# A change to a kernel

A Trainium2 kernel in raw Bass. Each change is traced through the code before it is run; then its result is given, and at the end why.

## The inputs

From the reference program:

~~~python
kernel_name = 'mk_conv_attn_hybrid_d2_conv_nchw512_59d656'
~~~

The reference program's inputs, by name, type and shape:

~~~text
x: float32 [8, 512, 32, 32]
L0_conv_gn_w: float32 [512]
L0_conv_gn_b: float32 [512]
L0_conv_w_qkv: float32 [1536, 512]
L0_conv_b_qkv: float32 [1536]
L0_conv_w_proj: float32 [512, 512]
L0_conv_b_proj: float32 [512]
L1_attn_W_qkv: float32 [1536, 512]
L1_attn_b_qkv: float32 [1536]
L1_attn_W_out: float32 [512, 512]
L1_attn_b_out: float32 [512]
L1_ffn_qidx: int32 [512, 512]
L1_ffn_scales: float32 [4096]
L1_ffn_W: float32 [512, 512]
~~~

## The kernel

This version passes the check below. Parts that the changes do not touch are left out, as marked.

~~~python
from contextlib import ExitStack
import concourse.bass as bass
from concourse import mybir
F32 = mybir.dt.float32
F32R = mybir.dt.float32r
I32 = mybir.dt.int32
ALU = mybir.AluOpType
ACT = mybir.ActivationFunctionType
AX_X = mybir.AxisListType.X
P = 128
B, C, L = 8, 512, 1024
CH = C // P
HEADS = 8
HD = C // HEADS
PAIRS = HEADS // 2
HALF = 512
SC = L // P
UNITS = PAIRS * SC
# ... lines 19 to 21 left out
HI, LO = 0, 1
SPLITS = ((HI, HI), (HI, LO), (LO, HI))
NF4 = (-1.0, -0.6961928009986877, -0.5250730514526367, -0.39491748809814453, -0.28444138169288635,
# ... lines 25 to 27 left out
QK_ORDER = [("Q", 0, 0), ("K", 0, 0), ("Q", 0, 1), ("K", 0, 1), ("K", 1, 0), ("Q", 1, 0), ("Q", 1, 1), ("K", 1, 1),
            ("Q", 2, 0), ("K", 2, 0), ("Q", 2, 1), ("K", 2, 1), ("Q", 3, 0), ("K", 3, 0), ("Q", 3, 1), ("K", 3, 1)]
def QK(kind, pair, half, rel=0):
    return ("QK", rel, QK_ORDER.index((kind, pair, half)))
def V(s, rel=0):
# ... lines 33 to 35 left out
WHOLE = (0, 1)
FILL = {
# ... lines 38 to 41 left out
    4: [(QK("K", 1, 0), WHOLE), (H(2), WHOLE)],
    5: [(QK("Q", 1, 0), WHOLE), (H(3), WHOLE)],
    6: [(QK("Q", 1, 1), WHOLE), (H(4), WHOLE), (H(5), WHOLE)],
    7: [(H(6), WHOLE), (H(7), WHOLE)],
    8 * 3: [(QK("K", 3, 1), WHOLE)],
    8 * 3 + 4: [(QK("Q", 0, 0, 1), WHOLE)],
    8 * 3 + 5: [(QK("K", 0, 0, 1), WHOLE)],
    8 * 3 + 6: [(QK("Q", 0, 1, 1), WHOLE), (V(0, 1), WHOLE)],
    8 * 3 + 7: [(V(1, 1), WHOLE), (V(2, 1), WHOLE)],
}
for _p in (1, 2):
    FILL[8 * _p] = [(QK("K", _p, 1), (0,))]
    FILL[8 * _p + 1] = [(QK("K", _p, 1), (1,))]
    FILL[8 * _p + 2] = [(QK("Q", _p + 1, 0), (0,))]
    FILL[8 * _p + 3] = [(QK("Q", _p + 1, 0), (1,))]
    FILL[8 * _p + 4] = [(QK("K", _p + 1, 0), WHOLE)]
# ... lines 58 to 67 stand in the diff
GN_LO = {25: (0, 1), 27: (2, 3)}
def exists(tile, b):
    if not isinstance(b, int):
        return True
    return {-1: tile[1] == 1, 0: tile[1] != -1, B - 1: tile[1] != 1, B: tile[1] == -1}.get(b, True)
def bank_of(tile):
    return TILES.index(tile) % 2
def bank_user_before(tile, b):
    n = TILES.index(tile)
    for m in range(n - 2, n - 2 * len(TILES), -2):
# ... lines 78 to 80 left out
        if exists(prev, prev_b):
# ... lines 82 to 84 left out
def layer0(nc, sem, x, w_qk_t, w_v_t, w_proj_t, b_v, vectors, group_mean, t_dram):
    ctx = ExitStack()
    def sb(name, shape, dt=F32):
        return ctx.enter_context(nc.sbuf_tensor(name, shape, dt))
    with ctx:
# ... lines 90 to 94 left out
        qq = sb("qq", [P, 2, 2, L], F32R)
        kk = sb("kk", [P, 2, 2, L], F32R)
# ... lines 97 to 102 left out
        BQ, BK, BP, GW, GB = range(5)
# ... lines 104 to 121 left out
        s_ps = [ctx.enter_context(nc.psum_tensor(f"scores{h}", [P, L], F32)) for h in range(2)]
        pv_ps = ctx.enter_context(nc.psum_tensor("pv_ps", [P, L], F32))
        fill_ps = [ctx.enter_context(nc.psum_tensor(f"fill{i}", [P, HALF], F32)) for i in range(2)]
        const_loaded, weights_loaded, weights_split = sem("const_loaded"), sem("weights_loaded"), sem("weights_split")
        weights_hi = sem("weights_hi")
        const_made = sem("const_made")
# ... lines 128 to 137 left out
        scores_ready = [sem(f"scores_ready{h}") for h in range(2)]
        max_ready = [sem(f"max_ready{h}") for h in range(2)]
        exp_done = [sem(f"exp_done{h}") for h in range(2)]
        inv_ready, vs_ready, pv_done = sem("inv_ready"), sem("vs_ready"), sem("pv_done")
        a_hi_done, a_done = sem("a_hi_done"), sem("a_done")
        t_stored = [sem(f"t_stored{i}") for i in range(2)]
        per_batch = {"QK": 16, "V": 8, "H": 8, "G": 2}
        def count(tile, b):
            return per_batch[tile[0]] * b + tile[2] + 1
        def wait(eng, s, value):
            if not isinstance(value, int) or value > 0:
                eng.wait_ge(s, value)
# ... lines 150 to 156 left out
        def _(sp):
# ... lines 158 to 200 left out
            def body(b):
                first, last = isinstance(b, int) and b == 0, isinstance(b, int) and b == B - 1
# ... lines 203 to 245 left out
        def _(pe):
            def split_product(out, stationary, moving, parts, n=CH):
                steps = [(c, a, m) for c in range(n) for a, m in SPLITS]
                cut = len(steps) // 2
                for part in parts:
                    for k in range(part * cut, (part + 1) * cut):
                        c, a, m = steps[k]
                        mm = pe.matmul(out, stationary(a, c), moving(m, c), start=(k == 0), stop=(k == len(steps) - 1))
                return mm
            def tile(t, b, parts):
                kind, rel, n = t
                out = fill_ps[bank_of(t)]
                if 0 in parts:
                    before = bank_user_before(t, b)
                    if before:
                        wait(pe, evacuated[before[0][0]], count(*before))
                    if kind in ("QK", "V") and rel == 1:
                        pe.wait_ge(xn_done, CH * (b + 2))
                    if kind == "H" and n == 0:
                        pe.wait_ge(a_done, PAIRS * b)
                if kind == "QK":
                    which, pair, half = QK_ORDER[n]
                    col = (pair if which == "Q" else PAIRS + pair) * P
                    mm = split_product(out[:, :], lambda a, c: wqk[:, a, c, col:col + P],
                                       lambda m, c: xn[:, m, c, half * HALF:(half + 1) * HALF], parts)
                elif kind == "V":
                    mm = split_product(out[:, :], lambda a, c: xn[:, a, c, n * P:(n + 1) * P],
                                       lambda m, c: wv[:, m, c, :], parts)
                elif kind == "H":
                    o, half = n // 2, n % 2
                    mm = split_product(out[:, :], lambda a, c: wp[:, a, c, o * P:(o + 1) * P],
                                       lambda m, c: a_sb[:, m, c, half * HALF:(half + 1) * HALF], parts)
                else:
                    pe.wait_ge(gn_aggregated, 2 * (b + 1) + n + 1)
                    mm = pe.matmul(out[:, 0:CH], gmat[:, :], mv[:, :, 0] if n == 0 else spread[:, :],
# ... lines 281 to 302 stand in the diff
                if s == 0:
                    wait(pe, a_done, PAIRS * b + k // SC)
                for half in range(2):
                    for h in range(2):
                        mm = pe.matmul(pv_ps[64 * h:64 * h + 64, half * HALF:(half + 1) * HALF],
                                       vs[:, k % 2, h * HD:(h + 1) * HD],
                                       probs[:, k % 2, h, half * HALF:(half + 1) * HALF],
                                       start=(s == 0), stop=(s == SC - 1))
                mm.then_inc(pv_done, 1)
            pe.wait_ge(const_loaded, 16 * 3)
            tile(G1, -1, WHOLE)
            tile(G2, -1, WHOLE)
            pe.wait_ge(weights_split, 4)
            for t in NEXT_QKV:
# ... lines 317 to 330 stand in the diff
                tile(H(j), B, WHOLE)
        @block.scalar
        def _(act):
            def evacuate(t, b):
                kind, rel, n = t
                bb = b + rel
                if kind != "QK":
                    return
                which, pair, half = QK_ORDER[n]
                act.wait_ge(ready["QK"], count(t, bb))
                cols = slice(half * HALF, (half + 1) * HALF)
                ps = fill_ps[bank_of(t)]
                if which == "K":
                    wait(act, scores_ready[1], UNITS * bb + SC * (pair - 1) + 4 * (half + 1))
                    dst = [kk[64 * h:64 * h + 64, h, HI, cols] for h in range(2)]
                    add = [bias[64 * h:64 * h + 64, BK, pair:pair + 1] for h in range(2)]
                else:
                    wait(act, scores_ready[1], UNITS * bb + SC * (pair - 1))
                    dst = [qq[64 * h:64 * h + 64, pair % 2, h, cols] for h in range(2)]
                    add = [bq_scaled[64 * h:64 * h + 64, pair:pair + 1] for h in range(2)]
                for h in range(2):
                    ins = nc.scalar.activation(dst[h], ps[64 * h:64 * h + 64, :], ACT.Identity, bias=add[h])
                ins.then_inc(qk_hi_done, 1)
            def exponentials(b, k):
                g = UNITS * b + k
                for h in range(2):
                    act.wait_ge(max_ready[h], g + 1)
                    wait(act, pv_done, g - 1 if not isinstance(g, int) or g > 1 else 0)
                    nc.scalar.activation(probs[:, k % 2, h, :], s_ps[h][:, :], ACT.Exp,
                                         bias=neg_max[:, k % 2, h:h + 1],
                                         accum_out=row_sum[:, k % 2, h:h + 1]).then_inc(exp_done[h], 1)
            def attention_hi(b, pair):
                act.wait_ge(pv_done, UNITS * b + SC * (pair + 1))
                wait(act, ready["H"], 8 * b)
                nc.scalar.activation(a_sb[:, HI, pair, :], pv_ps[:, :], ACT.Copy).then_inc(a_hi_done, 1)
            def normalised_hi(b, i):
                act.wait_ge(x_scaled, CH * b + i + 1)
                wait(act, ready["QK"], 16 * b)
                nc.scalar.activation(xn[:, HI, i, :], x_ring[:, i % 2, :], ACT.Copy).then_inc(xn_hi_done, 1)
            act.wait_ge(weights_loaded, 16)
            raw = stage[:, :].rearrange("p (c n) -> p c n", c=CH)
            nc.scalar.activation(wqk[:, HI, :, 0:C], raw[:, :, 0:C], ACT.Copy, scale=0.125).then_inc(weights_hi, 1)
            nc.scalar.activation(wqk[:, HI, :, C:], raw[:, :, C:], ACT.Copy).then_inc(weights_hi, 1)
            act.wait_ge(weights_loaded, 48)
            nc.scalar.activation(wv[:, HI, :, :].rearrange("p c n -> p (c n)"), stage[:, 0:CH * C],
                                 ACT.Copy).then_inc(weights_hi, 1)
            nc.scalar.activation(wp[:, HI, :, :].rearrange("p c n -> p (c n)"), stage[:, CH * C:],
                                 ACT.Copy).then_inc(weights_hi, 1)
# ... lines 379 to 383 left out
            def body(b):
                last = isinstance(b, int) and b == B - 1
# ... lines 386 to 400 left out
        def _(dve):
            def evacuate(t, b):
                kind, rel, n = t
                bb = b + rel
                ps = fill_ps[bank_of(t)]
                if kind == "QK":
                    which, pair, half = QK_ORDER[n]
                    dve.wait_ge(qk_hi_done, count(t, bb))
                    cols = slice(half * HALF, (half + 1) * HALF)
                    for h in range(2):
                        rows, other = slice(64 * h, 64 * h + 64), slice(64 - 64 * h, 128 - 64 * h)
                        if which == "K":
                            hi, dst, add = kk[rows, h, HI, cols], kk[rows, h, LO, cols], bias[rows, BK, pair:pair + 1]
                        else:
                            hi, dst = qq[rows, pair % 2, h, cols], qq[other, pair % 2, h, cols]
                            add = bq_scaled[rows, pair:pair + 1]
                        ins = nc.vector.scalar_tensor_tensor(out=dst, in0=ps[rows, :], scalar=add, in1=hi.bitcast(F32),
                                                             op0=ALU.add, op1=ALU.subtract)
                    ins.then_inc(evacuated["QK"], 1)
                elif kind == "V":
                    dve.wait_ge(ready["V"], count(t, bb))
                    wait(dve, vs_ready, UNITS * bb - SC + n + 1 if not isinstance(bb, int) or bb > 0 else 0)
                    nc.vector.tensor_tensor(v_sb[:, n, :], ps[:, :], bv_rows[:, :], ALU.add)\
                        .then_inc(evacuated["V"], 1)
                elif kind == "H":
                    o, half = n // 2, n % 2
                    dve.wait_ge(ready["H"], count(t, bb))
                    dve.wait_ge(res_loaded[o % 2], 32 * bb + 16 * (o // 2 + 1))
                    slot = x_ring[:, o % 2, half * HALF:(half + 1) * HALF]
                    nc.vector.scalar_tensor_tensor(out=slot, in0=ps[:, :], scalar=bias[:, BP, o:o + 1], in1=slot,
                                                   op0=ALU.add, op1=ALU.add).then_inc(evacuated["H"], 1)
                elif n == 0:
                    group_spread(bb)
                else:
                    dve.wait_ge(ready["G"], count(t, bb))
                    nc.vector.tensor_scalar(var_eps[:, :], ps[:, 0:CH], GN_EPS, None, ALU.add)\
                        .then_inc(evacuated["G"], 1)
            def statistics(b, i):
                dve.wait_ge(stats_loaded[i % 2], 32 * b + 16 * (i // 2 + 1))
                for half in range(2):
                    ins = nc.vector.bn_stats(st[:, i, half, :], x_ring[:, i % 2, half * HALF:(half + 1) * HALF])
                ins.then_inc(stats_done, 1)
# ... lines 443 to 448 left out
            def group_spread(b):
                dve.wait_ge(ready["G"], count(G1, b))
                nc.vector.tensor_copy(g_mean[:, :], fill_ps[bank_of(G1)][:, 0:CH]).then_inc(evacuated["G"], 1)
                dve.wait_ge(evacuated["G"], count(G1, b))
                nc.vector.tensor_tensor(dev[:, :], mv[:, :, 0], g_mean[:, :], ALU.subtract).then_inc(gn_chain, 1)
                dve.wait_ge(gn_chain, 2 * b + 1)
                nc.vector.tensor_tensor(dev2[:, :], dev[:, :], dev[:, :], ALU.mult).then_inc(gn_chain, 1)
                dve.wait_ge(gn_chain, 2 * b + 2)
                nc.vector.tensor_tensor(spread[:, :], dev2[:, :], mv[:, :, 1], ALU.add).then_inc(gn_aggregated, 1)
            def affine(b):
                dve.wait_ge(gn_power_out, b + 1)
                nc.vector.tensor_tensor(g_scale[:, :], rstd[:, :], bias[:, GW, :], ALU.mult).then_inc(gn_affine, 1)
                dve.wait_ge(gn_affine, 3 * b + 1)
                nc.vector.tensor_tensor(g_tmp[:, :], g_mean[:, :], g_scale[:, :], ALU.mult).then_inc(gn_affine, 1)
                dve.wait_ge(gn_affine, 3 * b + 2)
                nc.vector.tensor_tensor(g_shift[:, :], bias[:, GB, :], g_tmp[:, :], ALU.subtract).then_inc(gn_affine, 1)
            def scale_x(b, i):
# ... lines 466 to 468 left out
                slot = x_ring[:, i % 2, :]
                nc.vector.tensor_scalar(slot, slot, g_scale[:, i:i + 1], g_shift[:, i:i + 1], ALU.mult, ALU.add)\
                    .then_inc(x_scaled, 1)
            def normalised_lo(b, i):
                dve.wait_ge(xn_hi_done, CH * b + i + 1)
                nc.vector.tensor_tensor(xn[:, LO, i, :], x_ring[:, i % 2, :], xn[:, HI, i, :].bitcast(F32),
                                        ALU.subtract).then_inc(xn_done, 1)
            def attention_lo(b, pair):
                dve.wait_ge(a_hi_done, PAIRS * b + pair + 1)
# ... lines 478 to 488 stand in the diff
                nc.vector.reciprocal(inv_sum[:, k % 2, :], row_sum[:, k % 2, :]).then_inc(inv_ready, 1)
            nc.vector.memset(neg_half[:, :], -0.5).then_inc(const_made, 1)
            dve.wait_ge(const_loaded, 16 * 3)
            nc.vector.tensor_scalar(bq_scaled[:, :], bias[:, BQ, :], 0.125, None, ALU.mult).then_inc(const_made, 1)
            for i in range(CH):
                statistics(0, i)
            aggregate(0)
            evacuate(G1, -1)
            evacuate(G2, -1)
            raw = stage[:, :].rearrange("p (c n) -> p c n", c=CH)
            dve.wait_ge(weights_hi, 1)
            nc.vector.scalar_tensor_tensor(out=wqk[:, LO, :, 0:C], in0=raw[:, :, 0:C], scalar=0.125,
                                           in1=wqk[:, HI, :, 0:C].bitcast(F32), op0=ALU.mult, op1=ALU.subtract)\
                .then_inc(weights_split, 1)
            dve.wait_ge(weights_hi, 2)
            nc.vector.tensor_tensor(wqk[:, LO, :, C:], raw[:, :, C:], wqk[:, HI, :, C:].bitcast(F32), ALU.subtract)\
# ... lines 505 to 510 left out
            for n, w in ((0, wv), (1, wp)):
                dve.wait_ge(weights_hi, 3 + n)
                nc.vector.tensor_tensor(w[:, LO, :, :].rearrange("p c n -> p (c n)"),
                                        stage[:, n * CH * C:(n + 1) * CH * C],
                                        w[:, HI, :, :].rearrange("p c n -> p (c n)").bitcast(F32), ALU.subtract)\
                    .then_inc(weights_split, 1)
            scale_x(0, 2)
            scale_x(0, 3)
            normalised_lo(0, 2)
            normalised_lo(0, 3)
            for t in NEXT_QKV:
                evacuate(t, -1)
            def body(b):
# ... lines 524 to 539 stand in the diff
                            affine(b + 1)
                        for i in GN_SCALE.get(k, ()):
                            scale_x(b + 1, i)
                        for i in GN_LO.get(k, ()):
                            normalised_lo(b + 1, i)
            body_loop(dve, body)
            attention_lo(B - 1, PAIRS - 1)
            for j in range(8):
                evacuate(H(j), B)
        @block.gpsimd
        def _(pool):
            def power(b):
                pool.wait_ge(evacuated["G"], 2 * (b + 1))
# ... lines 553 to 555 left out
            def body(b):
                last = isinstance(b, int) and b == B - 1
                for k in range(UNITS):
                    g = UNITS * b + k
                    pair, s = k // SC, k % SC
                    pool.wait_ge(inv_ready, g + 1)
                    if pair == 0:
                        pool.wait_ge(evacuated["V"], 8 * b + s + 1)
                    wait(pool, pv_done, g - 1 if not isinstance(g, int) or g > 1 else 0)
                    nc.gpsimd.tensor_tensor(
                        vs[:, k % 2, :].rearrange("p (h d) -> p h d", h=2),
                        v_sb[:, s, pair * P:(pair + 1) * P].rearrange("p (h d) -> p h d", h=2),
                        inv_sum[:, k % 2, :].unsqueeze(2).to_broadcast([P, 2, HD]), ALU.mult).then_inc(vs_ready, 1)
                    if k == GN_POWER and not last:
# ... lines 570 to 584 stand in the diff
LATER = {"MEAN", "VAR", "CAST", "SPLIT"}
def step_exists(step, b):
    kind = step[0]
    if kind in ("N", "WF"):
        return isinstance(b, int) and b == 0
    if not isinstance(b, int):
        return True
    ffn = kind == "Y" or (kind in LATER and step[1] in (FFN0, FFN1))
    following = kind in LATER and not ffn
    return {-1: following, 0: not ffn, B - 1: not following, B: ffn}.get(b, True)
# ... lines 595 to 605 left out
def layer1(nc, sem, t_dram, w_kv_t, w_q, w_out_t, w_ffn_t, qidx, scales, b_v, vectors, consts, out):
    ctx = ExitStack()
    def sb(name, shape, dt=F32):
        return ctx.enter_context(nc.sbuf_tensor(name, shape, dt))
    with ctx:
# ... lines 611 to 624 left out
        resid = sb("resid", [P, 2, HALF])
# ... lines 626 to 630 left out
        BQ, BK, BO = range(3)
        cst = sb("cst", [P, 3, P])
        MEAN_OF, ONES, IDENT = range(3)
        sc = sb("sc", [P, CH, 8])
# ... lines 635 to 641 left out
        tile_ps = [ctx.enter_context(nc.psum_tensor(f"tile{i}", [P, HALF], F32)) for i in range(3)]
        kt_ps = [ctx.enter_context(nc.psum_tensor(f"kt_ps{i}", [P, HALF], F32)) for i in range(2)]
        ctx_ps = ctx.enter_context(nc.psum_tensor("ctx_ps", [P, PAIRS, P], F32))
        cast_ps = ctx.enter_context(nc.psum_tensor("cast_ps", [P, HALF], F32))
        var_ps = ctx.enter_context(nc.psum_tensor("var_ps", [P, HALF], F32))
        names = SHARED + ("T", "X")
        ready = {k: sem(f"l1_{k}_ready") for k in names}
        evacuated = {k: sem(f"l1_{k}_evacuated") for k in names}
        per = {"K": 8, "V": 8, "Y": 8, "WF": 4, "G": 4, "OB": 1, "A": 4, "O": 8, "T": 8, "X": 8}
        const_loaded, kv_loaded, kv_hi, kv_split = sem("l1_const_loaded"), sem("kv_loaded"), sem("kv_hi"), sem("kv_split")
        const_made = sem("l1_const_made")
        q_loaded, wft_loaded, nf4_chain, dequantised = sem("q_loaded"), sem("wft_loaded"), sem("nf4_chain"), sem("dequantised")
        xc_loaded = [sem(f"xc_loaded{h}") for h in range(2)]
        resid_loaded = [sem(f"resid_loaded{h}") for h in range(2)]
        stored = [sem(f"out_stored{h}") for h in range(2)]
        pool_chain, total_ready = sem("pool_chain"), sem("total_ready")
        mean_ready, centred, squared, sq_total_ready = sem("mean_ready"), sem("centred"), sem("squared"), sem("sq_total_ready")
        var_ready, eps_added, rstd_ready = sem("var_ready"), sem("eps_added"), sem("rstd_ready")
        diag_ready, cast_ready, normalised = sem("diag_ready"), sem("cast_ready"), sem("normalised")
        hi_done = {n: sem(f"norm{n}_hi_done") for n in (1, 2)}
        lo_done = {n: sem(f"norm{n}_lo_done") for n in (1, 2)}
        a_hi_done = sem("l1_a_hi_done")
        k_max_ready, k_exp_done, k_inv_ready, ctx_done = sem("k_max_ready"), sem("k_exp_done"), sem("k_inv_ready"), sem("ctx_done")
        def number(step):
            kind = step[0]
            if kind in ("K", "Y", "O"):
                return CH * step[2] + step[1]
            return 0 if kind == "OB" else step[1]
        def count(step, b):
            return per[step[0]] * (b - 1 if step[0] == "Y" else b) + number(step) + 1
        def job_index(b, job):
            return 4 * b + job - {-1: -2, B: 2}.get(b, 0) if isinstance(b, int) else 4 * b + job
        def norm_of(b, job):
            return (2, b - 1, job) if job in (FFN0, FFN1) else (1, b + 1, job - 2)
        def halves(t, half):
            return t[:, :, half * HALF:(half + 1) * HALF]
        def wait(eng, s, value):
            if not isinstance(value, int) or value > 0:
                eng.wait_ge(s, value)
# ... lines 681 to 692 left out
        def _(sp):
# ... lines 694 to 700 left out
            def step(s, b):
# ... lines 702 to 706 left out
                if kind == "O":
                    n = number(s)
                    wait(sp, evacuated["O"], 8 * b + n - 1)
                    if isinstance(b, int) and b == 0 and n == 0:
                        sp.wait_ge(dequantised, 4)
                    sp.dma_start(resid[:, n % 2, :], t_dram[b, s[1] * P:(s[1] + 1) * P, s[2] * HALF:(s[2] + 1) * HALF])\
                        .then_inc(resid_loaded[n % 2], 16)
                if kind == "Y" and s[1] == CH - 1:
                    sp.wait_ge(evacuated["Y"], count(s, b))
# ... lines 716 to 725 left out
            sp.dma_start(sc[:, :, :], scales.rearrange("(c p) n -> p c n", p=P)).then_inc(q_loaded, 16)
# ... lines 727 to 736 left out
        w_raw = t2[:, 0:2, :].rearrange("p a (b n) -> p (a b) n", b=2)
        w_lora = t2[:, 2:4, :].rearrange("p a (b n) -> p (a b) n", b=2)
        @block.tensor
        def _(pe):
            def split_product(out_ap, stationary, moving):
                for c in range(CH):
                    for n, (a, m) in enumerate(SPLITS):
                        mm = pe.matmul(out_ap, stationary(a, c), moving(m, c), start=(c == 0 and n == 0),
                                       stop=(c == CH - 1 and n == len(SPLITS) - 1))
                return mm
            def shared_tile(s, b):
                kind = s[0]
                ps = tile_ps[TILES1.index(s) % 3]
# ... lines 750 to 752 left out
                if kind == "K":
                    d, half = s[1], s[2]
                    pe.wait_ge(lo_done[1], 2 * b + half + 1)
                    mm = split_product(ps[:, :], lambda a, c: wkv[:, a, c, d * P:(d + 1) * P],
                                       lambda m, c: tn1[:, m, c, half * HALF:(half + 1) * HALF])
                elif kind == "V":
                    mm = split_product(ps[:, :], lambda a, c: tn1[:, a, c, s[1] * P:(s[1] + 1) * P],
                                       lambda m, c: wkv[:, m, c, C:])
                elif kind == "Y":
                    pe.wait_ge(lo_done[2], 2 * (b - 1) + s[2] + 1)
                    mm = split_product(ps[:, :], lambda a, c: wf[:, a, c, s[1] * P:(s[1] + 1) * P],
                                       lambda m, c: tn2[:, m, c, :])
                elif kind == "WF":
                    pe.wait_ge(wft_loaded, 16)
                    for m in range(CH):
                        mm = pe.matmul(ps[:, :], w_lora[:, m, s[1] * P:(s[1] + 1) * P], w_raw[:, m, :],
                                       start=(m == 0), stop=(m == CH - 1))
                elif kind == "G":
                    pe.wait_ge(ctx_done, b + 1)
                    mm = pe.matmul(ps[:, :], ctx_sb[:, s[1], :], wo[:, s[1], :], start=True, stop=True)
                elif kind == "OB":
                    pe.wait_ge(evacuated["G"], 4 * b + 4)
                    for o in range(CH):
                        for d in range(CH):
                            mm = pe.matmul(ps[:, o:o + 1], g_sb[:, d, o * P:(o + 1) * P], bias[:, BQ, d:d + 1],
                                           start=(d == 0), stop=(d == CH - 1))
                elif kind == "A":
                    pe.wait_ge(evacuated["G"], 4 * b + 4)
                    for d in range(CH):
                        mm = pe.matmul(ps[:, :], wq[:, d, s[1] * P:(s[1] + 1) * P], g_sb[:, d, :],
                                       start=(d == 0), stop=(d == CH - 1))
                else:
                    pe.wait_ge(evacuated["A"], 4 * b + 4)
                    mm = split_product(ps[:, :], lambda a, c: a_mat[:, a, c, s[1] * P:(s[1] + 1) * P],
                                       lambda m, c: tn1[:, m, c, s[2] * HALF:(s[2] + 1) * HALF])
                mm.then_inc(ready[kind], 1)
            def step(s, b):
# ... lines 790 to 792 left out
                elif kind == "T":
# ... lines 794 to 797 left out
                    for d in range(CH):
                        mm = pe.transpose(kt_ps[n % 2][:, d * P:(d + 1) * P], ke[:, d, n * P:(n + 1) * P], cst[:, IDENT, :])
                    mm.then_inc(ready["T"], 1)
                elif kind == "X":
                    n = s[1]
                    pe.wait_ge(evacuated["V"], 8 * b + n + 1)
                    pe.wait_ge(evacuated["T"], 8 * b + n + 1)
                    if n == 0:
                        wait(pe, ctx_done, b)
                    for p in range(PAIRS):
                        mm = pe.matmul(ctx_ps[:, p, :], v_sb[:, n % 2, p * P:(p + 1) * P], kt_sb[:, n % 2, p * P:(p + 1) * P],
                                       start=(n == 0 and p == 0), stop=(n == 7), skip_group_check=True)
                    mm.then_inc(ready["X"], 1)
                elif kind == "MEAN":
                    j = job_index(b, s[1])
                    pe.wait_ge(total_ready, j + 1)
                    wait(pe, normalised, j)
                    pe.matmul(cast_ps[:, :], cst[:, MEAN_OF, :], total[:, :], start=True, stop=True).then_inc(mean_ready, 1)
                elif kind == "VAR":
                    j = job_index(b, s[1])
                    pe.wait_ge(sq_total_ready, j + 1)
                    wait(pe, eps_added, j)
                    for n in range(4):
                        mm = pe.matmul(var_ps[:, n:n + 1], total[:, n * P:(n + 1) * P], cst[:, MEAN_OF, 0:1],
                                       start=True, stop=True)
                    mm.then_inc(var_ready, 1)
# ... lines 824 to 835 left out
        def _(act):
            def step(s, b):
                kind = s[0]
                ps = tile_ps[TILES1.index(s) % 3] if kind in SHARED else None
                if kind == "K":
                    d, half = s[1], s[2]
                    act.wait_ge(ready["K"], count(s, b))
                    wait(act, ready["A"], 4 * b)
                    nc.scalar.activation(ke[:, d, half * HALF:(half + 1) * HALF], ps[:, :], ACT.Identity,
                                         bias=bias[:, BK, d:d + 1]).then_inc(evacuated["K"], 1)
# ... lines 846 to 850 left out
                elif kind == "T":
                    act.wait_ge(ready["T"], count(s, b))
                    wait(act, ready["X"], 8 * b + s[1] - 1)
                    nc.scalar.activation(kt_sb[:, s[1] % 2, :], kt_ps[s[1] % 2][:, :], ACT.Copy).then_inc(evacuated["T"], 1)
                elif kind == "G":
                    act.wait_ge(ready["G"], count(s, b))
                    act.wait_ge(k_inv_ready, b + 1)
                    nc.scalar.activation(g_sb[:, s[1], :], ps[:, :], ACT.Copy, scale=k_inv[:, s[1]:s[1] + 1])\
                        .then_inc(evacuated["G"], 1)
                elif kind in ("A", "WF"):
                    act.wait_ge(ready[kind], count(s, b))
                    if kind == "A":
                        wait(act, ready["O"], 8 * b)
                    dst = a_mat if kind == "A" else wf
                    nc.scalar.activation(dst[:, HI, s[1], :], ps[:, :], ACT.Copy).then_inc(a_hi_done, 1)
                elif kind == "MEAN":
                    j = job_index(b, s[1])
                    n, bb, half = norm_of(b, s[1])
                    act.wait_ge(centred, j + 1)
                    wait(act, sq_total_ready, j)
                    nc.scalar.activation(sq[:, :, :], halves(xc, half), ACT.Square).then_inc(squared, 1)
                elif kind == "SPLIT":
                    n, bb, half = norm_of(b, s[1])
                    act.wait_ge(normalised, job_index(b, s[1]) + 1)
                    if n == 1:
                        wait(act, ready["O"], 8 * (bb - 1) + 4 * (half + 1) if not isinstance(bb, int) or bb > 0 else 0)
                        dst = halves(tn1[:, HI, :, :], half)
                    else:
                        if half == 1:
                            act.wait_ge(ready["Y"], 8 * bb + 4)
                        dst = tn2[:, HI, :, :]
                    nc.scalar.activation(dst, halves(xc, half), ACT.Copy).then_inc(hi_done[n], 1)
            act.wait_ge(kv_loaded, 16)
            nc.scalar.activation(wkv[:, HI, :, :], ke[:, :, :], ACT.Copy).then_inc(kv_hi, 1)
            for job in (NEXT0, NEXT1):
                step(("MEAN", job), -1)
                step(("SPLIT", job), -1)
            act.wait_ge(kv_split, 1)
# ... lines 889 to 912 stand in the diff
                if kind == "E":
                    d = s[1]
                    dve.wait_ge(evacuated["K"], 8 * b + 4 + d + 1)
# ... lines 916 to 922 stand in the diff
                    wait(dve, ready["X"], 8 * b + n - 1)
                    nc.vector.tensor_tensor(v_sb[:, n % 2, :], ps[:, :], bv_rows[:, :], ALU.add).then_inc(evacuated["V"], 1)
                elif kind == "X" and s[1] == 7:
                    dve.wait_ge(k_exp_done, CH * (b + 1))
                    nc.vector.reciprocal(k_inv[:, :], k_sum[:, :]).then_inc(k_inv_ready, 1)
                    dve.wait_ge(ready["X"], 8 * (b + 1))
                    for h in range(2):
                        rows = slice(64 * h, 64 * h + 64)
                        ins = nc.vector.tensor_copy(ctx_sb[rows, :, rows], ctx_ps[rows, :, rows])
                    ins.then_inc(ctx_done, 1)
                elif kind == "OB":
                    dve.wait_ge(ready["OB"], count(s, b))
                    nc.vector.tensor_tensor(ob[:, :], ps[:, 0:CH], bias[:, BO, :], ALU.add).then_inc(evacuated["OB"], 1)
                elif kind in ("A", "WF"):
                    dve.wait_ge(a_hi_done, 4 * (b + 1) + s[1] + 1 if kind == "A" else s[1] + 1)
                    dst = a_mat if kind == "A" else wf
                    nc.vector.tensor_tensor(dst[:, LO, s[1], :], ps[:, :], dst[:, HI, s[1], :].bitcast(F32), ALU.subtract)\
                        .then_inc(evacuated[kind], 1)
                elif kind == "O":
                    o, half, n = s[1], s[2], number(s)
                    dve.wait_ge(ready["O"], count(s, b))
                    dve.wait_ge(evacuated["OB"], b + 1)
                    dve.wait_ge(resid_loaded[n % 2], 16 * (4 * b + n // 2 + 1))
                    if o == 0:
                        wait(dve, stored[half], 16 * b)
                    nc.vector.scalar_tensor_tensor(out=t2[:, o, half * HALF:(half + 1) * HALF], in0=ps[:, :],
                                                   scalar=ob[:, o:o + 1], in1=resid[:, n % 2, :],
                                                   op0=ALU.add, op1=ALU.add).then_inc(evacuated["O"], 1)
                elif kind == "Y":
                    o, half = s[1], s[2]
                    dve.wait_ge(ready["Y"], count(s, b))
                    dst = t2[:, o, half * HALF:(half + 1) * HALF]
                    nc.vector.tensor_tensor(dst, ps[:, :], dst, ALU.add).then_inc(evacuated["Y"], 1)
# ... lines 956 to 962 left out
                elif kind == "VAR":
# ... lines 964 to 967 left out
                    wait(dve, cast_ready, j)
                    nc.vector.tensor_tensor(diag[:, :, :], cst[:, IDENT, :].unsqueeze(1).to_broadcast([P, 4, P]),
                                            rstd[:, :].unsqueeze(2).to_broadcast([P, 4, P]), ALU.mult).then_inc(diag_ready, 1)
# ... lines 971 to 977 left out
                elif kind == "SPLIT":
                    n, bb, half = norm_of(b, s[1])
                    dve.wait_ge(hi_done[n], 2 * bb + half + 1)
                    if n == 1:
                        hi, dst = halves(tn1[:, HI, :, :], half), halves(tn1[:, LO, :, :], half)
                    else:
                        hi, dst = tn2[:, HI, :, :], tn2[:, LO, :, :]
                    nc.vector.tensor_tensor(dst, halves(xc, half), hi.bitcast(F32), ALU.subtract).then_inc(lo_done[n], 1)
# ... lines 986 to 997 left out
        def _(pool):
# ... lines 999 to 1025 left out
def program(nc, x, w_qk_t, w_v_t, w_proj_t, b_v0, vectors0, group_mean,
            w_kv_t, w_q, w_out_t, w_ffn_t, qidx, scales, b_v1, vectors1, consts, t_dram, out):
    with ExitStack() as ctx:
        def sem(name):
            return ctx.enter_context(nc.semaphore(name))
        layer0(nc, sem, x, w_qk_t, w_v_t, w_proj_t, b_v0, vectors0, group_mean, t_dram)
        layer1(nc, sem, t_dram, w_kv_t, w_q, w_out_t, w_ffn_t, qidx, scales, b_v1, vectors1, consts, out)
def kernel(**inputs):
# ... lines 1034 to 1066 left out
    args = [nc.dram_tensor(k, v.shape, mybir.dt.from_np(v.dtype), kind="ExternalInput").ap() for k, v in arrays.items()]
    args.append(nc.dram_tensor("t_between", (B, C, L), F32).ap())
    args.append(nc.dram_tensor("out_0", (B, C, L), F32, kind="ExternalOutput").ap())
# ... lines 1070 to 1072 left out
~~~

## The check

Each version is built for the chip and then run in the instruction-level simulator with its race detector on. The run must end, and the outputs must be finite and agree with the reference within bounds. A version can fail by a data race, a semaphore race, a deadlock, NaN or inf, wrong values, a read of memory that it has not written, or a refusal by the build. The simulator fills memory that was never written with NaN and refuses most reads of bytes that still belong to an earlier tile. The race detector takes semaphore waits and drains, with what follows from them, as order. Queue order serves between TensorE's matmuls and transposes, except in the row-tile case below; on another engine it does not order a compute instruction's write after an earlier compute instruction's read, whatever the distance. It also counts as data races, when nothing orders them, two engines on one PSUM bank and 32-partition quadrant, reads included; two matmuls from different row tiles of one tiling mode into one bank and quadrant; and two Pool instructions in which different Q7 cores both read or both write the same 16 partitions, the cores being counted from each operand's start partition. A wait on an engine's compute instruction covers its earlier compute instructions. Most reads of SBUF or PSUM bytes last written under another tensor's name are refused, padding included.

## Change 1, to the kernel above

~~~diff
--- before.py
+++ after.py
@@ -58,10 +58,12 @@
     FILL[8 * _p + 5] = [(QK("Q", _p + 1, 1), (0,))]
     FILL[8 * _p + 6] = [(QK("Q", _p + 1, 1), (1,))]
 G1, G2 = ("G", 1, 0), ("G", 1, 1)
-FILL[8 * 2 + 2].append((G1, WHOLE))
+FILL[8 * 2 + 1].append((G1, WHOLE))
 FILL[8 * 2 + 4].append((G2, WHOLE))
 TILES = [t for k in range(UNITS) for t, parts in FILL.get(k, []) if 1 in parts]
 NEXT_QKV = [t for k in range(24, UNITS) for t, _ in FILL.get(k, []) if t[1] == 1]
+def deferred(k):
+    return k % SC < SC - 1 and [parts for _, parts in FILL.get(k, [])] == [(1,)]
 GN_STATS = {9: 0, 11: 1, 13: 2, 15: 3}
 GN_AGGREGATE, GN_POWER, GN_AFFINE = 16, 21, 22
 GN_SCALE = {24: (0, 1), 26: (2, 3)}
@@ -281,22 +283,21 @@
                                    start=True, stop=True)
                 if 1 in parts:
                     mm.then_inc(ready[kind], 1)
-            def scores(b, k):
+            def scores(b, k, h):
                 pair, s = k // SC, k % SC
                 g = UNITS * b + k
-                if s == 0:
+                if s == 0 and h == 0:
                     pe.wait_ge(evacuated["QK"], count(QK("Q", pair, 1), b))
-                if s % 4 == 0:
+                if s % 4 == 0 and h == 0:
                     pe.wait_ge(k_copied[s // 4], 32 * (PAIRS * b + pair + 1))
-                for h in range(2):
-                    wait(pe, exp_done[h], g)
-                    for half in range(2):
-                        for part in (HI, LO):
-                            mm = pe.matmul(s_ps[h][:, half * HALF:(half + 1) * HALF],
-                                           kk[:, h, part, s * P:(s + 1) * P],
-                                           qq[:, pair % 2, h, half * HALF:(half + 1) * HALF],
-                                           start=(part == HI), stop=(part == LO))
-                    mm.then_inc(scores_ready[h], 1)
+                wait(pe, exp_done[h], g)
+                for half in range(2):
+                    for part in (HI, LO):
+                        mm = pe.matmul(s_ps[h][:, half * HALF:(half + 1) * HALF],
+                                       kk[:, h, part, s * P:(s + 1) * P],
+                                       qq[:, pair % 2, h, half * HALF:(half + 1) * HALF],
+                                       start=(part == HI), stop=(part == LO))
+                mm.then_inc(scores_ready[h], 1)
             def values(b, k):
                 s = k % SC
                 pe.wait_ge(vs_ready, UNITS * b + k + 1)
@@ -317,14 +318,17 @@
                 tile(t, -1, WHOLE)
             def body(b):
                 for k in range(UNITS):
-                    scores(b, k)
+                    fill = [(t, parts) for t, parts in FILL.get(k, []) if exists(t, b)]
+                    scores(b, k, 0)
+                    for t, parts in fill[:1]:
+                        tile(t, b, parts)
+                    scores(b, k, 1)
                     if k > 0:
                         values(b, k - 1)
                     elif not isinstance(b, int) or b > 0:
                         values(b - 1, UNITS - 1)
-                    for t, parts in FILL.get(k, []):
-                        if exists(t, b):
-                            tile(t, b, parts)
+                    for t, parts in fill[1:]:
+                        tile(t, b, parts)
             body_loop(pe, body)
             values(B - 1, UNITS - 1)
             for j in range(8):
@@ -478,11 +482,12 @@
                 nc.vector.tensor_tensor(a_sb[:, LO, pair, :], pv_ps[:, :], a_sb[:, HI, pair, :].bitcast(F32),
                                         ALU.subtract).then_inc(a_done, 1)
             def maxima(b, k):
-                g = UNITS * b + k
                 for h in range(2):
-                    dve.wait_ge(scores_ready[h], g + 1)
+                    dve.wait_ge(scores_ready[h], UNITS * b + k + 1)
                     nc.vector.tensor_reduce(neg_max[:, k % 2, h:h + 1], s_ps[h][:, :], AX_X, ALU.max,
                                             negate=True).then_inc(max_ready[h], 1)
+            def inverse_sums(b, k):
+                g = UNITS * b + k
                 for h in range(2):
                     dve.wait_ge(exp_done[h], g + 1)
                 wait(dve, vs_ready, g - 1 if not isinstance(g, int) or g > 1 else 0)
@@ -524,16 +529,19 @@
                 last = isinstance(b, int) and b == B - 1
                 for k in range(UNITS):
                     maxima(b, k)
+                    if k % SC and deferred(k - 1):
+                        evacuate(FILL[k - 1][0][0], b)
+                    if not last and k in GN_STATS:
+                        statistics(b + 1, GN_STATS[k])
+                    inverse_sums(b, k)
                     if k % SC == 0 and k > 0:
                         attention_lo(b, k // SC - 1)
                     elif k == 0 and (not isinstance(b, int) or b > 0):
                         attention_lo(b - 1, PAIRS - 1)
                     for t, parts in FILL.get(k, []):
-                        if 1 in parts and exists(t, b):
+                        if 1 in parts and exists(t, b) and not deferred(k):
                             evacuate(t, b)
                     if not last:
-                        if k in GN_STATS:
-                            statistics(b + 1, GN_STATS[k])
                         if k == GN_AGGREGATE:
                             aggregate(b + 1)
                         if k == GN_AFFINE:
@@ -570,15 +578,19 @@
                         power(b + 1)
             body_loop(pool, body)
 FFN0, FFN1, NEXT0, NEXT1 = range(4)
+NF4_PARTS = 8
+N = lambda m, *parts: [("N", m, part) for part in parts]
 STEPS = (
-    [("K", 0, 0), ("K", 1, 0), ("MEAN", FFN0), ("K", 2, 0), ("K", 3, 0), ("K", 0, 1), ("K", 1, 1), ("E", 0), ("VAR", FFN0),
-     ("K", 2, 1), ("E", 1), ("CAST", FFN0), ("K", 3, 1), ("E", 2), ("SPLIT", FFN0), ("V", 0), ("E", 3), ("T", 0), ("V", 1),
-     ("MEAN", FFN1), ("T", 1), ("X", 0), ("Y", 0, 0), ("Y", 1, 0), ("VAR", FFN1), ("Y", 2, 0), ("Y", 3, 0), ("CAST", FFN1),
-     ("N", 0), ("V", 2), ("T", 2), ("X", 1), ("SPLIT", FFN1), ("MEAN", NEXT0), ("V", 3), ("T", 3), ("X", 2),
-     ("N", 1), ("V", 4), ("T", 4), ("X", 3), ("V", 5), ("T", 5), ("X", 4), ("VAR", NEXT0), ("N", 2), ("V", 6), ("T", 6), ("X", 5),
-     ("CAST", NEXT0), ("V", 7), ("T", 7), ("X", 6), ("MEAN", NEXT1), ("N", 3), ("Y", 0, 1), ("X", 7), ("Y", 1, 1), ("Y", 2, 1),
-     ("Y", 3, 1), ("VAR", NEXT1), ("WF", 0), ("WF", 1), ("WF", 2), ("WF", 3), ("G", 0), ("G", 1), ("G", 2), ("G", 3),
-     ("CAST", NEXT1), ("OB",), ("A", 0), ("A", 1), ("A", 2), ("A", 3)]
+    [("K", 0, 0), ("K", 1, 0), ("MEAN", FFN0), ("K", 2, 0), *N(0, 0), ("K", 3, 0), *N(0, 1), ("K", 0, 1), *N(0, 2),
+     ("K", 1, 1), ("E", 0), ("VAR", FFN0), *N(0, 3), ("K", 2, 1), ("E", 1), ("CAST", FFN0), ("K", 3, 1), ("E", 2), ("E", 3),
+     *N(0, 4), ("V", 0), ("SPLIT", FFN0), *N(0, 5), ("V", 1), ("T", 0), *N(0, 6), ("T", 1), ("X", 0), *N(0, 7), ("MEAN", FFN1),
+     ("Y", 0, 0), ("Y", 1, 0), ("Y", 2, 0), ("X", 1), *N(1, 0), ("V", 2), ("T", 2), ("VAR", FFN1), *N(1, 1, 2), ("Y", 3, 0),
+     ("CAST", FFN1), *N(1, 3, 4), ("V", 3), ("T", 3), ("X", 2), ("SPLIT", FFN1), *N(1, 5, 6), ("MEAN", NEXT0),
+     ("V", 4), ("T", 4), ("X", 3), *N(1, 7), *N(2, 0, 1), ("V", 5), ("T", 5), ("X", 4), *N(2, 2, 3), ("V", 6), ("T", 6),
+     ("X", 5), ("VAR", NEXT0), *N(2, 4, 5), ("V", 7), ("CAST", NEXT0), ("T", 7), ("X", 6), *N(2, 6, 7), ("MEAN", NEXT1),
+     ("Y", 0, 1), ("X", 7), *N(3, 0, 1, 2), ("Y", 1, 1), *N(3, 3, 4), ("Y", 2, 1), *N(3, 5, 6, 7),
+     ("G", 0), ("G", 1), ("G", 2), ("G", 3), ("Y", 3, 1), ("VAR", NEXT1), ("OB",), ("CAST", NEXT1),
+     ("A", 0), ("A", 1), ("A", 2), ("A", 3), ("WF", 0), ("WF", 1), ("WF", 2), ("WF", 3)]
     + [("O", o, 0) for o in range(CH)] + [("SPLIT", NEXT0)] + [("O", o, 1) for o in range(CH)] + [("SPLIT", NEXT1)])
 SHARED = ("K", "V", "Y", "WF", "G", "OB", "A", "O")
 TILES1 = [s for s in STEPS if s[0] in SHARED]
@@ -889,24 +901,27 @@
             iterations(act, step)
         @block.vector
         def _(dve):
-            def dequantise(m):
+            def dequantise(m, part):
                 base = m * (2 * len(NF4) - 1)
-                if m == 0:
+                if m == 0 and part == 0:
                     dve.wait_ge(q_loaded, 32)
-                for n, value in enumerate(NF4):
+                step_of_table = len(NF4) // NF4_PARTS
+                for n in range(part * step_of_table, (part + 1) * step_of_table):
+                    q, value = w_raw[:, m, :].bitcast(I32), NF4[n]
                     if n == 0:
-                        nc.vector.tensor_scalar(w_lora[:, m, :], w_raw[:, m, :].bitcast(I32), 0.0, value,
-                                                ALU.is_equal, ALU.mult).then_inc(nf4_chain, 1)
+                        nc.vector.tensor_scalar(w_lora[:, m, :], q, 0.0, value, ALU.is_equal, ALU.mult)\
+                            .then_inc(nf4_chain, 1)
                     else:
-                        nc.vector.tensor_scalar(resid[:, n % 2, :], w_raw[:, m, :].bitcast(I32), float(n), value,
-                                                ALU.is_equal, ALU.mult).then_inc(nf4_chain, 1)
+                        nc.vector.tensor_scalar(resid[:, n % 2, :], q, float(n), value, ALU.is_equal, ALU.mult)\
+                            .then_inc(nf4_chain, 1)
                         dve.wait_ge(nf4_chain, base + 2 * n)
                         nc.vector.tensor_tensor(w_lora[:, m, :], w_lora[:, m, :], resid[:, n % 2, :], ALU.add)\
                             .then_inc(nf4_chain, 1)
-                dve.wait_ge(nf4_chain, base + 2 * len(NF4) - 1)
-                blocks = w_lora[:, m, :].rearrange("p (k n) -> p k n", k=8)
-                nc.vector.tensor_tensor(blocks, blocks, sc[:, m, :].unsqueeze(2).to_broadcast([P, 8, C // 8]), ALU.mult)\
-                    .then_inc(dequantised, 1)
+                if part == NF4_PARTS - 1:
+                    dve.wait_ge(nf4_chain, base + 2 * len(NF4) - 1)
+                    blocks = w_lora[:, m, :].rearrange("p (k n) -> p k n", k=8)
+                    nc.vector.tensor_tensor(blocks, blocks, sc[:, m, :].unsqueeze(2).to_broadcast([P, 8, C // 8]),
+                                            ALU.mult).then_inc(dequantised, 1)
             def step(s, b):
                 kind = s[0]
                 ps = tile_ps[TILES1.index(s) % 3] if kind in SHARED else None
@@ -916,7 +931,7 @@
                     nc.vector.tensor_reduce(k_neg_max[:, d:d + 1], ke[:, d, :], AX_X, ALU.max, negate=True)\
                         .then_inc(k_max_ready, 1)
                 elif kind == "N":
-                    dequantise(s[1])
+                    dequantise(s[1], s[2])
                 elif kind == "V":
                     n = s[1]
                     dve.wait_ge(ready["V"], count(s, b))
~~~

### Trace

1. The diff, hunk by hunk.
 - `FILL[8 * 2 + 1].append((G1, WHOLE))`: G1 moves from trip 18 to 17. `deferred(k)` is new.
 - PE: `scores(b, k, h)` handles one head. The first fill tile goes between the heads, the rest after `values`. Touches `s_ps`, `fill_ps`, `scores_ready`, `exp_done`.
 - DVE: `maxima` is split from `inverse_sums`. A deferred evacuation and `statistics` sit between them. Touches `fill_ps`, `evacuated`, `x_ring`, `max_ready`, `inv_ready`.
 - Layer 1 `STEPS`: reordered, N cut into 8 parts, and the four WF tiles moved from before G to after A. Touches `tile_ps` (slots mod 3) and every counter indexed by step.
 - `dequantise(m, part)`: two table entries per part. Touches `resid`, `w_lora`, `nf4_chain`, `dequantised`. The N call passes `s[2]`.

2. G1 at trip 17. Does the bank order change? TILES keeps only tiles with part 1: K(2,1) at 17, G1, Q(3,0) at 19, in the same order as before, so the banks stand. G1's matmul waits `gn_aggregated, 2 * (b + 1) + n + 1`. `aggregate(b + 1)` runs on DVE at trip 16, before `group_spread` at the end of trip 17, and needs nothing from PE trip 17. It closes.

3. Deferred trips. `[(1,)]` matches 9, 11, 14, 19 and 22 among the printed entries; trip 17 has two entries and does not match. Can a first fill at trip k wait for an evacuation that needs `scores(k,1)`?
 - At trip 12, K(2,0)'s bank predecessor is K(1,1), evacuated in DVE trip 10. Q(2,0), deferred to 12, is in the other bank.
 - At trip 20, K(3,0)'s predecessor is G1 (trip 17). G2's predecessor is Q(3,0), deferred to DVE trip 20 after `maxima(20)`, but G2 is in `fill[1:]`, after both heads.
 - At trip 16, Q(2,1) was evacuated in DVE trip 15, so `scores(16,0)` can pass its wait on `evacuated["QK"]`.
 These close. The count order of `evacuated["QK"]` follows QK_ORDER: a deferred tile is evacuated before the next trip's fills.

4. Maxima before inverse sums. Can `neg_max[:, k % 2]` be overwritten while exp k-2 reads it? `inverse_sums(k-1)` waits `exp_done[h]` for k-1 before `maxima(k)`, and a wait on an engine's compute instruction covers its earlier compute instructions. `row_sum` is rewritten by exp k only after `max_ready` of k, which DVE raises after the reciprocal of k-2. It closes.

5. `statistics(b + 1, 0)` at trip 9 now precedes K(1,1)'s evacuation, which moved to trip 10. If SP issued that K copy before the statistics load, a cycle could form. The SP order is in lines left out, so nothing is concluded.

6. `dequantise`: 16 values in 8 parts gives `step_of_table` 2. Part 0 has n=0 (one increment) and n=1 (two, total 3); part 7 ends at 31. The final wait is `base + 2*16 - 1 = 31`, with base 31m. It agrees. `resid[:, n % 2, :]` is rewritten at n+2 after the wait at n+1, which covers the add of n. In the new order all of N precedes WF, and PE's WF step still waits for `wft_loaded`. It closes.

7. WF after A. Both kinds share one counter. ACT: `nc.scalar.activation(dst[:, HI, s[1], :], ps[:, :], ACT.Copy).then_inc(a_hi_done, 1)`, for A and WF alike. DVE: `dve.wait_ge(a_hi_done, 4 * (b + 1) + s[1] + 1 if kind == "A" else s[1] + 1)`. `step_exists` gives WF only at b = 0.
 - Old order, b = 0: WF raises it to 1..4, A to 5..8. DVE WF waits 1..4 and A waits 5..8. Exact.
 - New order, b = 0: ACT raises it to 1..4 with A and to 5..8 with WF. DVE reaches A0 first and waits for 5. Neither line is in the diff, so the formula stands.
 Question: can ACT reach 5 while DVE is parked at A0?

8. Reaching 5 needs ACT to finish A0..A3 and WF0, thus PE to issue A3 and WF0. PE tiles use `tile_ps[TILES1.index(s) % 3]`. A0, A1, A2, A3 are consecutive in TILES1, so A3 takes A0's bank and WF0 takes A1's. A0's evacuation is signalled by `evacuated["A"]`, which DVE increments only after passing the wait for 5. The bank-reuse wait itself is in lines 750 to 752, left out, but the passing code needs it: A3 overwrites the buffer that DVE's A0 subtract reads, and no printed line orders that write otherwise.
 - State: PE has issued A0, A1, A2 and waits for `evacuated["A"]` at A3. ACT has copied three, `a_hi_done` = 3, and waits for `ready["A"]` 4. DVE waits for `a_hi_done` 5.
 - No other instruction increments `a_hi_done` in layer 1; layer 0's semaphore of that variable name is a separate one.
 None of the three can move: a cycle at batch 0.

9. Could an earlier value rescue it? The b = -1 pass keeps only MEAN, VAR, CAST and SPLIT for NEXT jobs, and none of these increments `a_hi_done`, so it starts batch 0 at 0. Had PE been free to overwrite A0's bank, the result would be a race instead, but the three-bank rotation points to the wait.

10. The rest, briefly. E(3) now comes right after E(2), and its wait `8 * b + 4 + d + 1` for d = 3 is met by K(3,1), already issued. G0..G3 stay after X7, and OB stays after G. O still waits `evacuated["A"]`, which never arrives.

11. Weighing. The layer 0 moves close on printed lines, except the SP order in step 5, which is only possible. The WF/A swap against the shared count is certain on every schedule at batch 0 of layer 1: the A wait assumes WF's four increments came first. The forecast is that the run stops with PE, ACT and DVE waiting on one another.

Verdict before the run: it deadlocks (chance of passing: 3 in 100).

### Result

The version deadlocked.

~~~text
DeadlockException: Deadlock detected!
simulate(): machine quiescent with 18 timeline(s) still parked — deadlock:
  core 0 I-6158: parked on SemWait { wait: SyncWait { sync_type: semaphore, id: 161, ant_name: Some("l1_O_evacuated"), wait_mode: sem_ge_imm, wait_value: Some(1), wait_reg: None }, receive_overhead_ns: 0 }
  core 0 I-6701: parked on SemWait { wait: SyncWait { sync_type: semaphore, id: 160, ant_name: Some("l1_A_evacuated"), wait_mode: sem_ge_imm, wait_value: Some(1), wait_reg: None }, receive_overhead_ns: 12 }
  core 0 I-8366: parked on SemWait { wait: SyncWait { sync_type: semaphore, id: 150, ant_name: Some("l1_A_ready"), wait_mode: sem_ge_imm, wait_value: Some(4), wait_reg: None }, receive_overhead_ns: 8 }
  core 0 I-8908: parked on SemWait { wait: SyncWait { sync_type: semaphore, id: 195, ant_name: Some("l1_a_hi_done"), wait_mode: sem_ge_imm, wait_value: Some(5), wait_reg: None }, receive_overhead_ns: 7 }
[cut]
~~~

## Trying a fix

Steps 7 and 8 found it: the cut message parks PE at `l1_A_evacuated` 1, ACT at `l1_A_ready` 4, DVE at `l1_a_hi_done` 5. A repair can renumber DVE's batch-0 waits to ACT's order, A 1..4 and WF 5..8, keeping the reorder.

~~~diff
--- before.py
+++ after.py
@@ -950,5 +950,6 @@
                     nc.vector.tensor_tensor(ob[:, :], ps[:, 0:CH], bias[:, BO, :], ALU.add).then_inc(evacuated["OB"], 1)
                 elif kind in ("A", "WF"):
-                    dve.wait_ge(a_hi_done, 4 * (b + 1) + s[1] + 1 if kind == "A" else s[1] + 1)
+                    earlier = 4 if kind == "WF" else 0 if isinstance(b, int) and b == 0 else 4 * (b + 1)
+                    dve.wait_ge(a_hi_done, earlier + s[1] + 1)
                     dst = a_mat if kind == "A" else wf
                     nc.vector.tensor_tensor(dst[:, LO, s[1], :], ps[:, :], dst[:, HI, s[1], :].bitcast(F32), ALU.subtract)\
~~~

At batch 0 DVE now waits for 1 at A0, so its subtract frees the bank that A3 needs. WF then waits for 5 to 8; batch 1 still starts at 9, matching eight earlier increments. One queue raises the count, so each wait names its own copy. The remaining risk is a second fault, hidden until now, in the reordered layer 1 steps of later batches or in the left-out bank and load waits. Chance of passing: 87 in 100.

The patched version passed the check.

The run confirms that the renumbered waits end the deadlock and that the check finds no fault left; the patched version was not run on a chip. The patch cures the fault: each wait names its own tile's increment. It gives up no part of the change and adds no order beyond that. The constants still hold only for A before WF at batch 0, so another reorder of these two kinds would need them recounted.

## Why change 1 failed

A wait on a shared count names an increment only through its place in the issue order, so its value must follow that order. The rule comes from the code's own arithmetic. In the new order A's waits at batch 0 were four too high and WF's four too low. A's copies alone meet WF's old waits of 1 to 4, so with only A's waits mended DVE could have read a WF tile before ACT's copy of it; the deadlock hid this (not run).

A chip would likely hang too: the debugging page of the Trainium skill lists unsatisfiable semaphore waits as a cause of hangs (not run).

The trace in hindsight. The forecast before the first run was right; steps 7 and 8 decided it. The bank-reuse wait in step 8 rested on left-out lines; the message's parked wait on A's evacuation supports it. Step 5 left the order of the SP loads open; the patched version keeps these layer 0 moves and passes, which settles that doubt for the simulator. Step 11 claims too much where it says that the other layer 0 moves close on printed lines: the body of `aggregate` and ACT's order within a batch are left out too.

To carry over. When a change reorders steps of two kinds that increment one semaphore, recompute each wait value against the new issue order. A value too low can pass before its own increment; a value too high deadlocks if the missing increments depend on work that the wait holds up, here the release of the PSUM bank that A3 needs.
